# A change to a kernel

A Trainium2 kernel in Tile. Each change is traced through the code before it is run; then its result is given, and at the end why.

## The inputs

From the reference program:

~~~python
kernel_name = 'mk_conv_seq_d2_conv_nchw128_68a323'
~~~

The reference program's inputs, by name, type and shape:

~~~text
x: float32 [4, 128, 128, 128]
L0_conv_ln1_g: float32 [128]
L0_conv_ln1_b: float32 [128]
L0_conv_w_qkv: float32 [128, 384]
L0_conv_w_out: float32 [128, 128]
L0_conv_b_out: float32 [128]
L0_conv_ln2_g: float32 [128]
L0_conv_ln2_b: float32 [128]
L0_conv_w_p0: float32 [128, 256]
L0_conv_b_p0: float32 [256]
L0_conv_dw_k: float32 [256, 1, 5, 5]
L0_conv_bn_g: float32 [256]
L0_conv_bn_b: float32 [256]
L0_conv_w_p2: float32 [256, 128]
L0_conv_b_p2: float32 [128]
L1_conv_w1: float32 [128, 128, 3, 3]
L1_conv_w2: float32 [128, 128, 3, 3]
L1_conv_gamma1: float32 [128]
L1_conv_beta1: float32 [128]
L1_conv_gamma2: float32 [128]
L1_conv_beta2: float32 [128]
~~~

## The kernel

This version passes the check below. Parts that the changes do not touch are left out, as marked.

~~~python
from contextlib import ExitStack
import concourse.bass as bass
import concourse.tile as tile
from concourse import bass_isa, mybir
from concourse.masks import make_identity
from concourse._compat import with_exitstack
F32 = mybir.dt.float32
F8 = mybir.dt.float8e4
AF = mybir.ActivationFunctionType
ALU = mybir.AluOpType
AX = mybir.AxisListType
P = 128
HEADS = 4
HD = P // HEADS
RS = 16
STEP = RS - 2
NR = (P - RS) // STEP + 1
# ... lines 18 to 31 stand in the diff
def layers(
    ctx: ExitStack,
    tc: tile.TileContext,
    safe: bool,
    flag: bass.AP,
    x: bass.AP,
    ln1_g: bass.AP,
    ln1_b: bass.AP,
    w_qkv: bass.AP,
    w_out: bass.AP,
    b_out: bass.AP,
    ln2_g: bass.AP,
    ln2_b: bass.AP,
    w_p0: bass.AP,
    b_p0: bass.AP,
    dw_k: bass.AP,
    bn_g: bass.AP,
    bn_b: bass.AP,
    w_p2: bass.AP,
    b_p2: bass.AP,
    w1: bass.AP,
    w2: bass.AP,
    gamma1: bass.AP,
    beta1: bass.AP,
    gamma2: bass.AP,
    beta2: bass.AP,
    out: bass.AP,
):
    nc = tc.nc
    B = x.shape[0]
    PSUM = bass.MemoryType.PSUM
    tag = "s" if safe else "f"
    const = ctx.enter_context(tc.tile_pool(name=f"const_{tag}", bufs=1))
    dram = ctx.enter_context(
# ... lines 66 to 72 stand in the diff
        t = const.tile([P, n], F32, name=name)
        nc.sync.dma_start(out=t, in_=v.rearrange("(h p) -> p h", p=P))
        return t
    nc.scalar.preload_act_table_set("natural_log_exp_and_others")
    ident = const.tile([P, P], F32, name="ident")
    make_identity(nc, ident)
    avg = const.tile([P, P], F32, name="avg")
    nc.vector.memset(avg, 1.0 / P)
    center = const.tile([P, P], F32, name="center")
    nc.vector.tensor_scalar(center, ident, -1.0 / P, None, ALU.add)
    ones = const.tile([P, HD], F32, name="ones")
    nc.vector.memset(ones, 1.0)
    eps_t = const.tile([P, 1], F32, name="eps_t")
    nc.vector.memset(eps_t, LN_EPS)
    mhalf = const.tile([P, 2], F32, name="mhalf")
    nc.vector.memset(mhalf, -0.5)
    wqkv = const.tile([P, 3 * P], F32, name="wqkv")
    nc.sync.dma_start(out=wqkv, in_=w_qkv)
    g1, b1 = vector(ln1_g, "g1"), vector(ln1_b, "b1")
    wo = const.tile([P, P], F32, name="wo")
    nc.sync.dma_start(out=wo, in_=w_out)
    bo = vector(b_out, "bo")
    g2, b2 = vector(ln2_g, "g2"), vector(ln2_b, "b2")
# ... lines 96 to 103 stand in the diff
    bp2 = vector(b_p2, "bp2")
    ga1, be1 = vector(gamma1, "ga1"), vector(beta1, "be1")
    ga2, be2 = vector(gamma2, "ga2"), vector(beta2, "be2")
    with (
        tc.tile_pool(name=f"prep_{tag}", bufs=1) as prep,
        tc.tile_pool(name=f"ps_p_{tag}", bufs=1, space=PSUM) as ps_p,
    ):
        nc.vector.tensor_scalar(wqkv[:, :P], wqkv[:, :P], float(HD) ** -0.5, None, ALU.mult)
        pb = ps_p.tile([P, 8], F32, name="pb")
        qb = const.tile([P, 1], F32, name="qb")
        nc.tensor.matmul(pb[:, 0:1], wqkv[:, :P], b1, start=True, stop=True)
        nc.vector.tensor_copy(qb, pb[:, 0:1])
        bv = prep.tile([P, 1], F32, name="bv")
        nc.tensor.matmul(pb[:, 1:2], wqkv[:, 2 * P :], b1, start=True, stop=True)
        nc.vector.tensor_copy(bv, pb[:, 1:2])
        nc.tensor.matmul(pb[:, 2:3], wo, bv, start=True, stop=True)
        nc.vector.tensor_tensor(bo, pb[:, 2:3], bo, ALU.add)
        for h in range(2):
            nc.tensor.matmul(pb[:, 3 + h : 4 + h], wp0[:, h, :], b2, start=True, stop=True)
        nc.vector.tensor_tensor(bp0, pb[:, 3:5], bp0, ALU.add)
        nc.vector.tensor_scalar(wqkv, wqkv, g1, None, ALU.mult)
        nc.vector.tensor_scalar(wp0, wp0, g2, None, ALU.mult)
        if not safe:
            sq = prep.tile([P, 2 * P], F32, name="sq")
            nc.vector.tensor_tensor(sq, wqkv[:, : 2 * P], wqkv[:, : 2 * P], ALU.mult)
            all1 = prep.tile([P, P], F32, name="all1")
            nc.vector.memset(all1, 1.0)
            pn = ps_p.tile([P, 2 * P], F32, name="pn")
            nc.tensor.matmul(pn, all1, sq, start=True, stop=True)
            norm = prep.tile([P, 2 * HEADS], F32, name="norm")
            nc.vector.tensor_reduce(
                norm, pn.rearrange("p (h d) -> p h d", d=HD), AX.X, ALU.add
            )
            mask = prep.tile([P, HEADS], F32, name="mask")
            nc.vector.tensor_reduce(
                mask, ident.rearrange("p (h d) -> p h d", d=HD), AX.X, ALU.add
            )
            qb2 = prep.tile([P, 1], F32, name="qb2")
            nc.vector.tensor_tensor(qb2, qb, qb, ALU.mult)
            nc.vector.tensor_scalar(mask, mask, qb2, None, ALU.mult)
            pq = ps_p.tile([P, HEADS], F32, name="pq")
            nc.tensor.matmul(pq, all1, mask, start=True, stop=True)
            bound = prep.tile([P, HEADS], F32, name="bound")
            nc.vector.tensor_scalar(bound, norm[:, :HEADS], float(P), None, ALU.mult)
            nc.vector.tensor_tensor(bound, pq, bound, ALU.add)
            nc.vector.tensor_tensor(bound, bound, norm[:, HEADS:], ALU.mult)
            top = prep.tile([P, 1], F32, name="top")
            nc.vector.tensor_reduce(top, bound, AX.X, ALU.max)
            nc.vector.tensor_scalar(
                flag, top[0:1, :], MAX_SCORE**2 / (2.0 * P), None, ALU.is_ge
            )
    wq, kscale = [], []
    with tc.tile_pool(name=f"wprep_{tag}", bufs=2) as wprep:
        for n, w in enumerate((w1, w2)):
            wf = wprep.tile([P, 9 * P], F32, name="wf")
            nc.sync.dma_start(out=wf, in_=w)
            am = wprep.tile([P, 1], F32, name="am")
            nc.vector.tensor_reduce(am, wf, AX.X, ALU.max, apply_absolute_value=True)
            alpha = wprep.tile([P, 1], F32, name="alpha")
            nc.gpsimd.partition_all_reduce(alpha, am, P, bass_isa.ReduceOp.max)
            nc.vector.tensor_scalar(alpha, alpha, 1e-12, None, ALU.add)
            ks = const.tile([P, 1], F32, name=f"kscale{n}")
            nc.vector.tensor_scalar(ks, alpha, 1.0 / 105.0, None, ALU.mult)
            ra = wprep.tile([P, 1], F32, name="ra")
            nc.vector.reciprocal(ra, alpha)
            nc.vector.tensor_scalar(wf, wf, ra, 1.0, ALU.mult, ALU.min)
            nc.vector.tensor_scalar(wf, wf, -1.0, 7.0, ALU.max, ALU.mult)
            nc.vector.tensor_scalar(wf, wf, ROUND, None, ALU.add)
            q = const.tile([P, 9, P], F8, name=f"wq{n}")
            nc.vector.tensor_scalar(
                q.rearrange("p t o -> p (t o)"), wf, ROUND, None, ALU.subtract, saturate=False
# ... lines 175 to 201 stand in the diff
                pc = ps_m.tile([P, 512], F32, name="pm")
                nc.tensor.matmul(pc[:, :n], center, src(), start=True, stop=True)
                sq = work.tile([P, 512], F32, name="sq")
                nc.scalar.activation(sq[:, :n], pc[:, :n], AF.Square)
                held["pc"], held["sq"] = pc, sq
            def tail():
                pv = ps_m.tile([P, 512], F32, name="pm")
                nc.tensor.matmul(pv[:, :n], avg, held["sq"][:, :n], start=True, stop=True)
                rstd = work.tile([P, 512], F32, name="rstd")
                nc.scalar.activation(rstd[:, :n], pv[:, :n], AF.Ln, bias=eps_t)
                nc.scalar.activation(rstd[:, :n], rstd[:, :n], AF.Exp, scale=-0.5)
                nc.vector.tensor_tensor(dst(), held["pc"][:, :n], rstd[:, :n], ALU.mult)
            return [head, tail]
        def rows_of(t, r, n):
            return t[:, r : r + n, :].rearrange("p r c -> p (r c)")
# ... lines 217 to 227 stand in the diff
                qs[t] = yp.tile([P, RS, P], F32, name="q")
                if i:
                    nc.gpsimd.tensor_copy(rows_of(qs[t], 0, 2), rows_of(qs[t - 1], RS - 2, 2))
                for held, name in ((yr, "yr"), (kr, "kr")):
                    held[t] = yp.tile([P, NR, RS, RS], F32, name=name)
                    if i:
                        nc.gpsimd.tensor_copy(
# ... lines 235 to 247 stand in the diff
                        pm = ps_m.tile([P, 512], F32, name="pm")
                        nc.tensor.matmul(
                            pm[:, : n * P], wqkv[:, m * P : (m + 1) * P], xh[:, : n * P],
                            start=True, stop=True,
                        )
                        if m:
                            nc.scalar.copy(kr[t][:, :, r : r + n, :], windows(pm, n))
                        else:
                            nc.scalar.activation(
                                rows_of(qs[t], r, n), pm[:, : n * P], AF.Identity, bias=qb
                            )
                steps.append(project)
            return steps
        def post_steps(t):
            b, i = bands[t]
            last = i == NR - 1
            rows = RS if last else STEP
            def begin():
                o = ob[t]
                if i:
                    nc.gpsimd.tensor_tensor(o[:, 0:2, :], o[:, 0:2, :], ob[t - 1][:, RS - 2 :, :], ALU.add)
# ... lines 269 to 297 stand in the diff
                    )
                    held["xf"] = xf
                def xn(n=n, held=held):
# ... lines 301 to 366 stand in the diff
            S = {}
            def begin():
                ob[t] = op.tile([P, RS, P], F32, name="ob")
            def queries(j, hs, r=0, n=RS):
                return qs[t][hs, r : r + n, j * STEP : j * STEP + RS]
            def region(src, j):
                return src[t][:, j].rearrange("p r c -> p (r c)")
            def values_in(j):
                pv = ps_m.tile([P, 2, P], F32, name="pm")
                for c in range(2):
                    nc.tensor.matmul(
                        pv[:, c, :], region(yr, j)[:, c * P : (c + 1) * P], wqkv[:, 2 * P :], start=True, stop=True
                    )
                v = attn_t.tile([P, 2, P], F32, name="v")
                nc.scalar.copy(v, pv)
                S["v", j] = v
            def scores(j):
                sc = [ps_s.tile([P, 2, 2, NT], F32, name=f"sc{p}") for p in range(2)]
                for kc in range(2):
                    for h in range(HEADS):
                        hs = slice(h * HD, (h + 1) * HD)
                        nc.tensor.matmul(
                            sc[h // 2][:, h % 2, kc, :].rearrange("p (r c) -> p r c", c=RS),
                            region(kr, j)[hs, kc * P : (kc + 1) * P], queries(j, hs),
                            start=True, stop=True,
                        )
                S["pt", j] = []
                for p in range(2):
                    pt = att.tile([P, 2, 2, NT], F32, name="pt")
                    nc.scalar.activation(pt, sc[p], AF.Exp)
                    S["pt", j].append(pt)
            def scores_safe(j):
                S["pt", j] = [att.tile([P, 2, 2, NT], F32, name="pt") for p in range(2)]
                qt = attn_t.tile([P, NT], F32, name="rd")
                nc.vector.tensor_copy(
                    qt.rearrange("p (r c) -> p r c", c=RS), queries(j, slice(0, P))
                )
                for h in range(HEADS):
                    hs = slice(h * HD, (h + 1) * HD)
                    sc = ps_s.tile([P, 2, 2, NT], F32, name=f"sc{h % 2}")
                    for c in range(2):
                        nc.tensor.matmul(
                            sc[:, 0, c, :],
                            qt[hs, c * P : (c + 1) * P], region(kr, j)[hs],
                            start=True, stop=True,
                        )
                    nmax = small.tile([P, 2], F32, name="nmax")
                    nc.vector.tensor_reduce(nmax, sc[:, 0], AX.X, ALU.max, negate=True)
                    pr = attn_t.tile([P, 2, NT], F32, name="pr")
                    den = small.tile([P, 2], F32, name="den")
                    for c in range(2):
                        nc.scalar.activation(
                            pr[:, c, :], sc[:, 0, c, :], AF.Exp, bias=nmax[:, c : c + 1],
# ... lines 420 to 422 left out
                    for c in range(2):
                        nc.gpsimd.tensor_scalar(
                            pr[:, c, :], pr[:, c, :], den[:, c : c + 1], 1.0, ALU.mult, ALU.mult
                        )
                    for kc in range(2):
                        for c in range(2):
                            nc.tensor.transpose(
                                sc[:, 1, kc, c * P : (c + 1) * P], pr[:, c, kc * P : (kc + 1) * P], ident
                            )
                    nc.scalar.copy(S["pt", j][h // 2][:, h % 2], sc[:, 1])
            def values(j):
                pt, v = S.pop(("pt", j)), S.pop(("v", j))
                po = ps_o.tile([P, 2, NT], F32, name="po")
                for m in range(1 if safe else 2):
                    for kc in range(2):
                        for h in range(HEADS):
                            hs = slice(h * HD, (h + 1) * HD)
                            nc.tensor.matmul(
                                po[hs, m, :], ones if m else v[:, kc, hs], pt[h // 2][:, h % 2, kc, :],
                                start=(kc == 0), stop=(kc == 1),
                            )
                o, po_ = ob[t], po[:, 0, :].rearrange("p (r c) -> p r c", c=RS)
                new = o[:, :, j * STEP + 2 if j else 0 : j * STEP + RS]
                part = attn_t.tile([P, RS, 2], F32, name="part")
                if safe:
                    nc.vector.tensor_copy(new, po_[:, :, 2 if j else 0 :])
                    if j:
                        nc.vector.tensor_copy(part, po_[:, :, 0:2])
                else:
                    rd = attn_t.tile([P, NT], F32, name="rd")
                    nc.vector.reciprocal(rd, po[:, 1, :])
                    rd_ = rd.rearrange("p (r c) -> p r c", c=RS)
                    nc.vector.tensor_tensor(new, po_[:, :, 2 if j else 0 :], rd_[:, :, 2 if j else 0 :], ALU.mult)
                    if j:
                        nc.vector.tensor_tensor(part, po_[:, :, 0:2], rd_[:, :, 0:2], ALU.mult)
                if j:
                    seam = o[:, :, j * STEP : j * STEP + 2]
                    nc.gpsimd.tensor_tensor(seam, seam, part, ALU.add)
            steps = []
            for s in range(NR + 1):
                def one(s=s):
                    if s == 0:
                        begin()
                    if s < NR:
                        (scores_safe if safe else scores)(s)
                def two(s=s):
                    if s < NR:
                        values_in(s)
                    if s:
                        values(s - 1)
                steps += [one, two]
            return steps
        def interleave(main, *others):
            at = [0] * len(others)
            for n, step in enumerate(main):
                step()
                for m, other in enumerate(others):
                    upto = len(other) * (n + 1) // len(main)
                    for s in other[at[m] : upto]:
# ... lines 482 to 504 stand in the diff
        else:
            nc.vector.tensor_scalar(rs, var, ks, None, ALU.mult)
            nc.vector.tensor_scalar(rs, rs, ks, BN_EPS, ALU.mult, ALU.add)
        nc.gpsimd.tensor_tensor(rs, rs, mhalf[:, :n], ALU.pow)
        scale = const.tile([P, n], F32, name=f"scale{name}")
        nc.vector.tensor_tensor(scale, rs, gamma, ALU.mult)
        if ks is not None:
            nc.vector.tensor_scalar(scale, scale, ks, None, ALU.mult)
        shift = const.tile([P, n], F32, name=f"shift{name}")
# ... lines 514 to 520 stand in the diff
        q = pool.tile([P, QW, QW], F8, name=name)
        nc.gpsimd.memset(q[:, 0, :], 0.0)
        nc.gpsimd.memset(q[:, QW - 1, :], 0.0)
        nc.gpsimd.memset(q[:, 1 : QW - 1, 0:1], 0.0)
        nc.gpsimd.memset(q[:, 1 : QW - 1, QW - 1 :], 0.0)
        return q
    def conv3x3(q, w, k):
        pc = ps_c.tile([P, RB, P], F32, name="pc")
        for t in range(9):
            dy, dx = divmod(t, 3)
            nc.tensor.matmul(
                pc, w[:, t, :], q[:, k * RB + dy : k * RB + dy + RB, dx : dx + P],
                start=(t == 0), stop=(t == 8),
            )
        return pc
    def stats_of(st, n, pc):
        nc.vector.bn_stats(st[:, n, :], pc.rearrange("p r c -> p (r c)"))
    blocks = [(b, k) for b in range(B) for k in range(NBLK)]
    q1 = [padded(q1p, f"q1_{b}") for b in range(B)]
    with (
        tc.tile_pool(name="ld", bufs=3) as ld,
        tc.tile_pool(name="bw", bufs=2) as bw,
        tc.tile_pool(name="ps_b", bufs=2, space=PSUM) as ps_b,
    ):
        loaded = {}
        def load(n):
# ... lines 547 to 553 stand in the diff
        def first_stats(n):
            b, k = blocks[n]
            stats_of(st1, n, conv3x3(q1[b], wq[0], k))
        load(0)
        load(1)
        for n, (b, k) in enumerate(blocks):
            if n + 2 < len(blocks):
                load(n + 2)
            cv, xf = loaded.pop(n)
# ... lines 563 to 569 stand in the diff
            for h in range(2):
                nc.tensor.matmul(pb, wp2[:, h, :], ge[:, h, :], start=(h == 0), stop=(h == 1))
            y = ld.tile([P, RB * P], F32, name="y")
            nc.vector.scalar_tensor_tensor(y, pb, bp2, xf, ALU.add, ALU.add)
            nc.sync.dma_start(out=id_d[b][:, k * RB * P : (k + 1) * RB * P], in_=y)
            a = bw.tile([P, RB * P], F32, name="a")
            nc.gpsimd.tensor_scalar(a, y, 1.0, 0.0, ALU.min, ALU.max)
            nc.vector.tensor_scalar(a, a, 15.0, ROUND, ALU.mult, ALU.add)
            nc.vector.tensor_scalar(
                q1[b][:, 1 + k * RB : 1 + (k + 1) * RB, 1 : 1 + P],
                a.rearrange("p (r c) -> p r c", c=P), ROUND, None, ALU.subtract, saturate=False,
            )
            if k:
                first_stats(n - 1)
            if k == NBLK - 1:
                first_stats(n)
    sc1, sh1 = batchnorm([st1], 1, ga1, be1, kscale[0], "1")
    nc.vector.tensor_scalar(sc1, sc1, 15.0, None, ALU.mult)
    nc.vector.tensor_scalar(sh1, sh1, 15.0, None, ALU.mult)
    q2p = ctx.enter_context(tc.tile_pool(name="q2p", bufs=1))
    q2 = [padded(q2p, f"q2_{b}") for b in range(B)]
    ew = ctx.enter_context(tc.tile_pool(name="ew", bufs=3))
    for n, (b, k) in enumerate(blocks):
        pc = conv3x3(q1[b], wq[0], k)
        a = ew.tile([P, RB * P], F32, name="a")
        nc.scalar.activation(a, pc.rearrange("p r c -> p (r c)"), AF.Relu, bias=sh1, scale=sc1)
        nc.vector.tensor_scalar(a, a, 15.0, ROUND, ALU.min, ALU.add)
        nc.vector.tensor_scalar(
            q2[b][:, 1 + k * RB : 1 + (k + 1) * RB, 1 : 1 + P],
            a.rearrange("p (r c) -> p r c", c=P), ROUND, None, ALU.subtract, saturate=False,
        )
        if k:
            stats_of(st2, n - 1, conv3x3(q2[b], wq[1], k - 1))
        if k == NBLK - 1:
            stats_of(st2, n, conv3x3(q2[b], wq[1], k))
    sc2, sh2 = batchnorm([st2], 1, ga2, be2, kscale[1], "2")
    idt = {}
    def load_id(n):
        b, k = blocks[n]
        t = ew.tile([P, RB * P], F32, name="idt")
        nc.sync.dma_start(out=t, in_=id_d[b][:, k * RB * P : (k + 1) * RB * P])
        idt[n] = t
    load_id(0)
    load_id(1)
    for n, (b, k) in enumerate(blocks):
        if n + 2 < len(blocks):
            load_id(n + 2)
        pc = conv3x3(q2[b], wq[1], k)
        z = ew.tile([P, RB * P], F32, name="z")
        nc.scalar.activation(z, pc.rearrange("p r c -> p (r c)"), AF.Identity, bias=sh2, scale=sc2)
        nc.vector.tensor_tensor(z, z, idt.pop(n), ALU.add)
        nc.sync.dma_start(
            out=out[b, :, k * RB : (k + 1) * RB, :].rearrange("c r w -> c (r w)"), in_=z
        )
def conv_seq_kernel(tc: tile.TileContext, *args: bass.AP):
    nc = tc.nc
    with tc.tile_pool(name="flag", bufs=1) as fp:
        flag = fp.tile([1, 1], mybir.dt.int32, name="flag")
        layers(tc, False, flag, *args)
# ... lines 629 to 639 stand in the diff
    "L0_conv_bn_g", "L0_conv_bn_b", "L0_conv_w_p2", "L0_conv_b_p2", "L1_conv_w1", "L1_conv_w2",
    "L1_conv_gamma1", "L1_conv_beta1", "L1_conv_gamma2", "L1_conv_beta2",
]
def kernel(**inputs):
    import numpy as _np
    import concourse.bacc as _bacc
    import concourse.tile as _tile
    from concourse import mybir as _mybir
    from concourse.bass_utils import run_bass_kernel_spmd as _run
    nc = _bacc.Bacc("TRN2", target_bir_lowering=False, num_devices=1)
    arrays, args = {}, []
    for name in _INS:
        a = _np.asarray(inputs[name])
        if name in ("L1_conv_w1", "L1_conv_w2"):
            o, i = a.shape[:2]
            a = a.transpose(1, 2, 3, 0).reshape(i, 9 * o)
        a = _np.ascontiguousarray(a)
        arrays[f"in_{name}_dram"] = a
        args.append(nc.dram_tensor(f"in_{name}_dram", a.shape, _mybir.dt.from_np(a.dtype), kind="ExternalInput").ap())
    args.append(nc.dram_tensor("out_0_dram", tuple(inputs["x"].shape), _mybir.dt.float32, kind="ExternalOutput").ap())
    with _tile.TileContext(nc) as tc:
        conv_seq_kernel(tc, *args)
    r = _run(nc, [arrays], core_ids=[0])
    return r.results[0]["out_0_dram"]
~~~

## The check

Each version is built for the chip and then run in the instruction-level simulator with its race detector on. The run must end, and the outputs must be finite and agree with the reference within bounds. A version can fail by a data race, a semaphore race, a deadlock, NaN or inf, wrong values, a read of memory that it has not written, or a refusal by the build. The simulator fills memory that was never written with NaN and refuses most reads of bytes that still belong to an earlier tile. Tile gives a tile its slot at its first write; tiles of one tag take their slots in the order in which the code first writes them, while other ready work may be reordered; a deadlock over slots is found when the kernel is built.

## Change 1, to the kernel above

~~~diff
--- before.py
+++ after.py
@@ -18,14 +18,17 @@
 NT = RS * RS
 RB = 4
 NBLK = P // RB
-PADW = P + 4
 QW = P + 2
 LN_EPS = 1e-5
 BN_EPS = 1e-5
 ROUND = 12582912.0
 N_TAPS = 25
-PE_TAPS = 6
 MAX_SCORE = 64.0
+NU = 2
+UR = P // NU
+GR = 16
+CW = P // 2 + 2
+NCK = 8
 def row_chunks(start, stop, n=RB):
     return [(r, min(n, stop - r)) for r in range(start, stop, n)]
 @with_exitstack
@@ -66,7 +69,12 @@
         tc.tile_pool(name=f"dram_{tag}", bufs=1, space=bass.MemoryType.DRAM)
     )
     xf_d = [dram.tile([P, P * P], F32, name=f"xf_d{b}") for b in range(B)]
-    cv_d = [dram.tile([P, 2, P * P], F32, name=f"cv_d{b}") for b in range(B)]
+    y2_d = [
+        [dram.tile([UR + 4, 2, 2 * P, CW], F32, name=f"y2_d{b}{u}") for u in range(NU)]
+        for b in range(B)
+    ]
+    cv_d = [dram.tile([P // GR, 2 * P, GR * P], F32, name=f"cv_d{b}") for b in range(B)]
+    dw_d = dram.tile([NCK, P, 16 * 3 * 32], F32, name="dw_d")
     id_d = [dram.tile([P, P * P], F32, name=f"id_d{b}") for b in range(B)]
     def vector(v, name):
         n = v.shape[0] // P
@@ -96,8 +104,6 @@
     wp0 = const.tile([P, 2, P], F32, name="wp0")
     nc.sync.dma_start(out=wp0, in_=w_p0.rearrange("p (h m) -> p h m", h=2))
     bp0 = vector(b_p0, "bp0")
-    dwk = const.tile([P, 2, N_TAPS], F32, name="dwk")
-    nc.sync.dma_start(out=dwk, in_=dw_k.rearrange("(h p) o i j -> p h (o i j)", p=P))
     bng, bnb = vector(bn_g, "bng"), vector(bn_b, "bnb")
     wp2 = const.tile([P, 2, P], F32, name="wp2")
     nc.sync.dma_start(out=wp2, in_=w_p2.rearrange("(h p) m -> p h m", p=P))
@@ -175,27 +181,68 @@
             )
             wq.append(q)
             kscale.append(ks)
+    quad = const.tile([P, HEADS], F32, name="quad")
+    nc.vector.tensor_reduce(quad, ident.rearrange("p (q d) -> p q d", d=32), AX.X, ALU.add)
+    with (
+        tc.tile_pool(name=f"dwp_{tag}", bufs=1) as dwp,
+        tc.tile_pool(name=f"ps_w_{tag}", bufs=4, space=PSUM) as ps_w,
+    ):
+        zero = dwp.tile([P, 2 * 2 * 2 * CW], F32, name="zero")
+        nc.gpsimd.memset(zero, 0.0)
+        for b in range(B):
+            for d in (y2_d[b][0][0:2], y2_d[b][NU - 1][UR + 2 :]):
+                nc.sync.dma_start(
+                    out=d.rearrange("r e c x -> (r e c x)").rearrange("(p n) -> p n", p=P), in_=zero
+                )
+        dwk = dwp.tile([P, 2, N_TAPS], F32, name="dwk")
+        nc.sync.dma_start(out=dwk, in_=dw_k.rearrange("(h p) o i j -> p h (o i j)", p=P))
+        pk = ps_w.tile([P, 2 * P], F32, name="pw")
+        for h in range(2):
+            nc.tensor.transpose(pk[:N_TAPS, h * P : (h + 1) * P], dwk[:, h, :], ident)
+        taps = dwp.tile([N_TAPS, 2 * P], F32, name="taps")
+        nc.vector.tensor_copy(taps, pk[:N_TAPS])
+        pick = dwp.tile([N_TAPS, 35, 7], F32, name="pick")
+        nc.gpsimd.memset(pick, 0.0)
+        for k in range(N_TAPS):
+            dy, dx = divmod(k, 5)
+            nc.vector.tensor_copy(pick[:, dy + 15, dx + 1 : dx + 2], ident[:N_TAPS, k : k + 1])
+        wst = dwp.tile([P, NCK, 16, 3, 32], F32, name="wst")
+        ms = [dwp.tile([N_TAPS, 2, 32, 2], F32, name=f"m{n}") for n in range(4)]
+        for m in ms:
+            nc.gpsimd.memset(m, 0.0)
+        for n in range(3 * 32):
+            s, ro, eo = n // 32, n % 32 // 2, n % 2
+            m = ms[n % 4]
+            for half in range(2):
+                nc.vector.tensor_copy(
+                    m[:, half, : GR + 4, :],
+                    pick[:, 15 - ro : 15 - ro + GR + 4, 2 * s - eo + 1 : 2 * s - eo + 3],
+                )
+            pw = ps_w.tile([P, 2 * P], F32, name="pw")
+            nc.tensor.matmul(pw, m.rearrange("t a r e -> t (a r e)"), taps, start=True, stop=True)
+            for half in range(2):
+                hs = slice(64 * half, 64 * half + 64)
+                o = wst[hs, :, :, s, 2 * ro + eo]
+                i_ = pw[hs].rearrange("p (k a c) -> p k a c", k=NCK, a=2)[:, :, half, :]
+                if half:
+                    nc.scalar.copy(o, i_)
+                else:
+                    nc.vector.tensor_copy(o, i_)
+        for k in range(NCK):
+            nc.sync.dma_start(out=dw_d[k], in_=wst[:, k].rearrange("p c s m -> p (c s m)"))
     bands = [(b, i) for b in range(B) for i in range(NR)]
-    n_stat0 = B * sum(len(conv_rows_chunks(i)) for i in range(NR))
-    st0 = const.tile([P, 2, n_stat0, 6], F32, name="st0")
-    st1 = const.tile([P, B * NBLK, 6], F32, name="st1")
-    st2 = const.tile([P, B * NBLK, 6], F32, name="st2")
+    units = [(b, u) for b in range(B) for u in range(NU)]
+    st0 = const.tile([P, NCK, 2, 4, len(units), 6], F32, name="st0")
     with ExitStack() as actx:
         pool = lambda name, bufs, **k: actx.enter_context(
             tc.tile_pool(name=f"{name}_{tag}", bufs=bufs, **k)
         )
-        dgp = pool("dgp", 1)
-        xp, yp, op = pool("xp", 3), pool("yp", 2), pool("op", 2)
-        y2p, accp = pool("y2p", 2), pool("accp", 2)
+        xp, rp, yp, op = pool("xp", 3), pool("rp", 2), pool("yp", 2), pool("op", 2)
+        y2p, up, cp = pool("y2p", 2), pool("up", 2), pool("cp", 2)
         work, att, attn_t = pool("work", 2), pool("att", 2 if safe else 3), pool("attn_t", 2 if safe else 3)
         small = pool("small", 6)
         ps_s, ps_o, ps_m = (pool(n, k, space=PSUM) for n, k in (("ps_s", 1), ("ps_o", 1), ("ps_m", 3)))
-        diag = dgp.tile([P, 2, PE_TAPS, P], F32, name="diag")
-        for h in range(2):
-            for t in range(PE_TAPS):
-                nc.vector.tensor_scalar(diag[:, h, t, :], ident, dwk[:, h, t : t + 1], None, ALU.mult)
-        xb, yr, qs, kr, ob, y2 = {}, {}, {}, {}, {}, {}
-        stat_at = [0]
+        xb, yr, qs, kr, ob = {}, {}, {}, {}, {}
         def normalise(src, n, dst):
             held = {}
             def head():
@@ -217,11 +264,24 @@
         def windows(a, n):
             a = a[:, : n * P]
             return bass.AP(a.tensor, a.offset, [a.ap[0], [STEP, NR], [P, n], [1, RS]])
-        def load_band(t):
+        def load_rows(pool, name, t, r, n):
             b, i = bands[t]
-            xt = xp.tile([P, RS, P], F32, name="xt")
-            nc.sync.dma_start(out=xt, in_=x[b, :, i * STEP : i * STEP + RS, :])
-            xb[t] = xt
+            xt = pool.tile([P, 512], F32, name=name)
+            nc.sync.dma_start(
+                out=xt[:, : n * P].rearrange("p (r c) -> p r c", c=P),
+                in_=x[b, :, i * STEP + r : i * STEP + r + n, :],
+            )
+            return xt
+        def row_blocks(t):
+            return row_chunks(0 if bands[t][1] == 0 else 2, RS)
+        def load_ahead(t, r):
+            blocks = row_blocks(t)
+            at = [r_ for r_, _ in blocks].index(r) + 2
+            if at < len(blocks):
+                xb[t, blocks[at][0]] = load_rows(xp, "xt", t, *blocks[at])
+            elif t + 1 < len(bands):
+                nxt = row_blocks(t + 1)[at - len(blocks)]
+                xb[t + 1, nxt[0]] = load_rows(xp, "xt", t + 1, *nxt)
         def ln1_steps(t):
             b, i = bands[t]
             def begin():
@@ -235,13 +295,14 @@
                             held[t][:, :, 0:2, :], held[t - 1][:, :, RS - 2 :, :]
                         )
             steps = [begin]
-            for r, n in row_chunks(0 if i == 0 else 2, RS):
+            for r, n in row_blocks(t):
                 held = {}
                 def xn(n=n, held=held):
                     held["xn"] = work.tile([P, 512], F32, name="xn")
                     return held["xn"][:, : n * P]
-                steps += normalise(lambda r=r, n=n: rows_of(xb[t], r, n), n * P, xn)
+                steps += normalise(lambda r=r, n=n: xb.pop((t, r))[:, : n * P], n * P, xn)
                 def project(r=r, n=n, held=held):
+                    load_ahead(t, r)
                     xh = held["xn"]
                     nc.gpsimd.tensor_copy(yr[t][:, :, r : r + n, :], windows(xh, n))
                     for m in range(2):
@@ -269,29 +330,16 @@
                     nc.gpsimd.tensor_scalar(o[:, 0:2, :], o[:, 0:2, :], 0.5, 1.0, ALU.mult, ALU.mult)
                 seam = o[:, :rows, STEP : STEP * NR].rearrange("p r (j c) -> p r j c", c=STEP)[:, :, :, 0:2]
                 nc.gpsimd.tensor_scalar(seam, seam, 0.5, 1.0, ALU.mult, ALU.mult)
-                y2[t] = []
-                for h in range(2):
-                    y = y2p.tile([P, RS + 6, PADW], F32, name=f"y2_{h}")
-                    nc.gpsimd.memset(y[:, :, 0:2], 0.0)
-                    nc.gpsimd.memset(y[:, :, PADW - 2 :], 0.0)
-                    if i == 0:
-                        nc.gpsimd.memset(y[:, 2:4, 2 : 2 + P], 0.0)
-                    else:
-                        nc.gpsimd.tensor_copy(
-                            y[:, 0:4, 2 : 2 + P], y2[t - 1][h][:, STEP : STEP + 4, 2 : 2 + P]
-                        )
-                    if last:
-                        nc.gpsimd.memset(y[:, RS + 4 :, 2 : 2 + P], 0.0)
-                    y2[t].append(y)
             steps = [begin]
             for r, n in row_chunks(0, rows):
                 held = {}
                 def project(r=r, n=n, held=held):
                     pm = ps_m.tile([P, 512], F32, name="pm")
                     nc.tensor.matmul(pm[:, : n * P], wo, rows_of(ob[t], r, n), start=True, stop=True)
+                    xr = load_rows(rp, "xr", t, r, n)
                     xf = work.tile([P, 512], F32, name="xf")
                     nc.vector.scalar_tensor_tensor(
-                        xf[:, : n * P], pm[:, : n * P], bo, rows_of(xb[t], r, n), ALU.add, ALU.add
+                        xf[:, : n * P], pm[:, : n * P], bo, xr[:, : n * P], ALU.add, ALU.add
                     )
                     nc.sync.dma_start(
                         out=xf_d[b][:, (i * STEP + r) * P : (i * STEP + r + n) * P], in_=xf[:, : n * P]
@@ -301,66 +349,94 @@
                     held["xn"] = work.tile([P, 512], F32, name="xn")
                     return held["xn"][:, : n * P]
                 def p0(r=r, n=n, held=held):
+                    row = i * STEP + r
                     for h in range(2):
                         pm = ps_m.tile([P, 512], F32, name="pm")
                         nc.tensor.matmul(
                             pm[:, : n * P], wp0[:, h, :], held["xn"][:, : n * P], start=True, stop=True
                         )
+                        y = y2p.tile([P, RB, 2, CW], F32, name=f"y2_{h}")
+                        nc.gpsimd.memset(y[:, :, :, 0:1], 0.0)
+                        nc.gpsimd.memset(y[:, :, :, CW - 1 :], 0.0)
                         nc.scalar.activation(
-                            y2[t][h][:, 4 + r : 4 + r + n, 2 : 2 + P],
-                            pm[:, : n * P].rearrange("p (r c) -> p r c", c=P),
+                            y[:, :n, :, 1 : CW - 1],
+                            pm[:, : n * P].rearrange("p (r c e) -> p r e c", r=n, e=2),
                             AF.Identity, bias=bp0[:, h : h + 1],
                         )
+                        for u in range(NU):
+                            a, z = max(row, u * UR - 2), min(row + n, (u + 1) * UR + 2)
+                            if a < z:
+                                nc.sync.dma_start(
+                                    out=y2_d[b][u][
+                                        a - u * UR + 2 : z - u * UR + 2, :, h * P : (h + 1) * P, :
+                                    ].rearrange("r e p x -> p (r e) x"),
+                                    in_=y[:, a - row : z - row].rearrange("p r e x -> p (r e) x"),
+                                )
                 steps.append(project)
                 steps += normalise(lambda n=n, held=held: held["xf"][:, : n * P], n * P, xn)
                 steps.append(p0)
             return steps
-        def conv_steps(t):
-            b, i = bands[t]
-            r0, r1 = conv_rows(i)
-            off = 2 - STEP * i
-            steps = []
-            def tap(h, k, r, n):
-                dy, dx = divmod(k, 5)
-                return y2[t][h][:, r + off + dy : r + off + dy + n, dx : dx + P]
-            for g, gn in row_chunks(r0, r1, 2 * RB):
-                for h in range(2):
-                    held = {}
-                    chunks = row_chunks(g, g + gn)
-                    def first(h=h, g=g, chunks=chunks, held=held):
-                        held["acc"] = accp.tile([P, 2 * RB, P], F32, name="acc")
-                        for r, n in chunks:
-                            pm = ps_m.tile([P, RB, P], F32, name="pm")
-                            for k in range(PE_TAPS):
+        def conv_steps(n):
+            b, u = units[n]
+            steps, U = [], {}
+            def load(k):
+                ut = up.tile([P, 4, 16, CW], F32, name="u")
+                wt = up.tile([P, 16, 3, 32], F32, name="w")
+                nc.sync.dma_start(out=wt.rearrange("p c s m -> p (c s m)"), in_=dw_d[k])
+                for half in range(2):
+                    ch = 32 * k + 16 * half
+                    for a, z in ((0, GR), (GR, GR + 4)):
+                        nc.sync.dma_start(
+                            out=ut[64 * half + 2 * a : 64 * half + 2 * z].rearrange(
+                                "p g c x -> p g (c x)"
+                            ),
+                            in_=bass.AP(
+                                y2_d[b][u].tensor,
+                                y2_d[b][u][a, 0, ch, 0:1].offset,
+                                [[2 * P * CW, 2 * (z - a)], [GR * 2 * 2 * P * CW, 4], [1, 16 * CW]],
+                            ),
+                        )
+                U[k] = ut, wt
+            def pair(k, jj):
+                ut, wt = U[k]
+                pc = [ps_m.tile([P, 2, 256], F32, name="pm") for _ in range(2)]
+                for j in range(2):
+                    for s in range(3):
+                        for half in range(2):
+                            hs = slice(64 * half, 64 * half + 2 * GR + 8)
+                            for q in range(4):
+                                c = 8 * jj + 4 * j + q
                                 nc.tensor.matmul(
-                                    pm[:, :n, :], diag[:, h, k, :], tap(h, k, r, n),
-                                    start=(k == 0), stop=(k == PE_TAPS - 1),
+                                    pc[half][32 * q : 32 * q + 32, j, :].rearrange(
+                                        "p (g x) -> p g x", g=4
+                                    ),
+                                    wt[hs, c, s, :], ut[hs, :, c, s : s + 64],
+                                    start=(s == 0), stop=(s == 2),
                                 )
-                            nc.vector.scalar_tensor_tensor(
-                                held["acc"][:, r - g : r - g + n, :], tap(h, PE_TAPS, r, n),
-                                dwk[:, h, PE_TAPS : PE_TAPS + 1], pm[:, :n, :], ALU.mult, ALU.add,
-                            )
-                    def more(k, h=h, g=g, gn=gn, held=held):
-                        a = held["acc"][:, :gn, :]
-                        nc.vector.scalar_tensor_tensor(
-                            a, tap(h, k, g, gn), dwk[:, h, k : k + 1], a, ALU.mult, ALU.add
-                        )
-                    def finish(h=h, g=g, gn=gn, chunks=chunks, held=held):
-                        a = held["acc"]
-                        for n_, (r, n) in enumerate(chunks):
-                            nc.vector.bn_stats(
-                                st0[:, h, stat_at[0] + n_, :], rows_of(a, r - g, n)
-                            )
+                for half in range(2):
+                    cv = cp.tile([P, 2, 4, 64], F32, name=f"c{half}")
+                    nc.scalar.copy(cv.rearrange("p j g x -> p (j g x)"), pc[half].rearrange("p j n -> p (j n)"))
+                    for j in range(2):
+                        nc.vector.bn_stats(
+                            st0[:, k, half, 2 * jj + j, n, :], cv[:, j].rearrange("p g x -> p (g x)")
+                        )
+                        ch = 32 * k + 16 * half + 8 * jj + 4 * j
                         nc.sync.dma_start(
-                            out=cv_d[b][:, h, g * P : (g + gn) * P], in_=rows_of(a, 0, gn)
-                        )
-                        if h:
-                            stat_at[0] += len(chunks)
-                    steps.append(first)
-                    rest = list(range(PE_TAPS + 1, N_TAPS))
-                    for a in range(0, len(rest), 2):
-                        steps.append(lambda ks=rest[a : a + 2], more=more: [more(k) for k in ks])
-                    steps.append(finish)
+                            out=bass.AP(
+                                cv_d[b].tensor,
+                                cv_d[b][4 * u, ch, 0:1].offset,
+                                [[64, P], [2 * P * GR * P, 4], [1, 64]],
+                            ),
+                            in_=cv[:, j],
+                        )
+            for k in range(NCK):
+                def one(k=k):
+                    if k == 0:
+                        load(0)
+                    if k + 1 < NCK:
+                        load(k + 1)
+                    pair(k, 0)
+                steps += [one, lambda k=k: pair(k, 1)]
             return steps
         def attention(t):
             b, i = bands[t]
@@ -482,23 +558,35 @@
                         s()
                     at[m] = upto
         T = len(bands)
-        load_band(0)
+        todo, done = [], 0
+        for n_, blk in enumerate(row_blocks(0)[:2]):
+            xb[0, blk[0]] = load_rows(xp, "xt", 0, *blk)
         for s in ln1_steps(0):
             s()
         for t in range(T):
-            if t + 1 < T:
-                load_band(t + 1)
             side = post_steps(t - 1) if t >= 1 else []
             side += ln1_steps(t + 1) if t + 1 < T else []
-            interleave(attention(t), side, conv_steps(t - 2) if t >= 2 else [])
-        interleave(post_steps(T - 1), conv_steps(T - 2))
-        for s in conv_steps(T - 1):
+            conv = []
+            if t >= 2:
+                b, i = bands[t - 2]
+                if i == 4:
+                    todo += conv_steps(2 * b)
+                    share = -(-len(todo) // 4)
+                elif i == NR - 1:
+                    todo += conv_steps(2 * b + 1)
+                    share = -(-len(todo) // 5)
+                if todo:
+                    conv, todo = todo[:share], todo[share:]
+            interleave(attention(t), side, conv)
+        interleave(post_steps(T - 1), todo)
+        for s in conv_steps(len(units) - 1):
             s()
     def batchnorm(stats, n, gamma, beta, ks, name):
         mv = const.tile([P, n, 2], F32, name=f"mv{name}")
         for h in range(n):
             nc.vector.bn_aggr(mv[:, h, :], stats[h].rearrange("p c s -> p (c s)"))
-        mean, var = mv[:, :, 0], mv[:, :, 1]
+        return affine(mv[:, :, 0], mv[:, :, 1], n, gamma, beta, ks, name)
+    def affine(mean, var, n, gamma, beta, ks, name):
         rs = const.tile([P, n], F32, name=f"rs{name}")
         if ks is None:
             nc.vector.tensor_scalar(rs, var, BN_EPS, None, ALU.add)
@@ -514,7 +602,39 @@
         nc.vector.tensor_tensor(shift, mean, scale, ALU.mult)
         nc.vector.tensor_tensor(shift, beta, shift, ALU.subtract)
         return scale, shift
-    sc0, sh0 = batchnorm([st0[:, h] for h in range(2)], 2, bng, bnb, None, "0")
+    mv0 = const.tile([P, 2, 2], F32, name="mv0")
+    with (
+        tc.tile_pool(name=f"bn0_{tag}", bufs=1) as bn0,
+        tc.tile_pool(name=f"ps_q_{tag}", bufs=1, space=PSUM) as ps_q,
+    ):
+        nk = NCK * 2 * 4
+        mv = bn0.tile([P, 2, nk], F32, name="mvp")
+        flat = st0.rearrange("p k a j n s -> p (k a j) (n s)")
+        for k in range(nk):
+            nc.vector.bn_aggr(mv[:, :, k], flat[:, k, :])
+        sq = bn0.tile([P, nk], F32, name="sqp")
+        nc.vector.tensor_tensor(sq, mv[:, 0, :], mv[:, 0, :], ALU.mult)
+        nc.vector.tensor_tensor(mv[:, 1, :], mv[:, 1, :], sq, ALU.add)
+        all1 = bn0.tile([P, 1], F32, name="all1")
+        nc.vector.memset(all1, 1.0 / 32)
+        pq = ps_q.tile([P, 2, 2], F32, name="pq")
+        for m in range(2):
+            ex = bn0.tile([P, nk, 4], F32, name=f"ex{m}")
+            for q in range(4):
+                nc.vector.tensor_scalar(ex[:, :, q], mv[:, m, :], quad[:, q : q + 1], None, ALU.mult)
+            for h in range(2):
+                nc.tensor.matmul(
+                    pq[:, m, h : h + 1],
+                    ex.rearrange("p k q -> p (k q)")[:, h * P : (h + 1) * P], all1,
+                    start=True, stop=True,
+                )
+        nc.vector.tensor_copy(mv0, pq)
+        sq0 = bn0.tile([P, 2], F32, name="sq0")
+        nc.vector.tensor_tensor(sq0, mv0[:, 0, :], mv0[:, 0, :], ALU.mult)
+        nc.vector.tensor_tensor(mv0[:, 1, :], mv0[:, 1, :], sq0, ALU.subtract)
+    sc0, sh0 = affine(mv0[:, 0, :], mv0[:, 1, :], 2, bng, bnb, None, "0")
+    st1 = const.tile([P, B * NBLK, 6], F32, name="st1")
+    st2 = const.tile([P, B * NBLK, 6], F32, name="st2")
     q1p = ctx.enter_context(tc.tile_pool(name="q1p", bufs=1))
     ps_c = ctx.enter_context(tc.tile_pool(name="ps_c", bufs=4, space=PSUM))
     def padded(pool, name):
@@ -547,7 +667,12 @@
             b, k = blocks[n]
             px = slice(k * RB * P, (k + 1) * RB * P)
             cv = ld.tile([P, 2, RB * P], F32, name="cv")
-            nc.sync.dma_start(out=cv, in_=cv_d[b][:, :, px])
+            nc.sync.dma_start(
+                out=cv,
+                in_=cv_d[b][k // 4].rearrange("(h p) n -> p h n", p=P)[
+                    :, :, k % 4 * RB * P : (k % 4 + 1) * RB * P
+                ],
+            )
             xf = ld.tile([P, RB * P], F32, name="xfl")
             nc.sync.dma_start(out=xf, in_=xf_d[b][:, px])
             loaded[n] = cv, xf
@@ -563,7 +688,9 @@
             ge = bw.tile([P, 2, RB * P], F32, name="ge")
             for h in range(2):
                 nc.scalar.activation(
-                    ge[:, h, :], cv[:, h, :], AF.Gelu, bias=sh0[:, h : h + 1], scale=sc0[:, h : h + 1]
+                    ge[:, h, :].rearrange("p (r c e) -> p r e c", r=RB, e=2),
+                    cv[:, h, :].rearrange("p (r e c) -> p r e c", r=RB, e=2),
+                    AF.Gelu, bias=sh0[:, h : h + 1], scale=sc0[:, h : h + 1],
                 )
             nc.scalar.activation(ge, ge, AF.Gelu)
             pb = ps_b.tile([P, RB * P], F32, name="pb")
@@ -629,11 +756,6 @@
         large = nc.values_load(flag[0:1, 0:1])
         with tc.If(large > 0):
             layers(tc, True, flag, *args)
-def conv_rows(i):
-    return (0 if i == 0 else STEP * i - 2), (P if i == NR - 1 else STEP * (i + 1) - 2)
-def conv_rows_chunks(i):
-    r0, r1 = conv_rows(i)
-    return [c for g, gn in row_chunks(r0, r1, 2 * RB) for c in row_chunks(g, g + gn)]
 _INS = [
     "x", "L0_conv_ln1_g", "L0_conv_ln1_b", "L0_conv_w_qkv", "L0_conv_w_out", "L0_conv_b_out",
     "L0_conv_ln2_g", "L0_conv_ln2_b", "L0_conv_w_p0", "L0_conv_b_p0", "L0_conv_dw_k",
~~~

### Trace

1. Hunks in the diff's order.
 - Constants: `NU=2`, `UR=64`, `GR=16`, `CW=66`, `NCK=8`; `PADW` and `PE_TAPS` go.
 - DRAM: `y2_d[b][u]` is [68,2,256,66], `cv_d[b]` is [8,256,2048], `dw_d` is [8,128,1536].
 - `dwk` moves from `const` into `dwp`.
 - New preparation: `quad`, `zero`, `pick`, `ms`, `wst`, and PSUM tag `pw` (4 buffers).
 - `st0` is reshaped; pools `rp`, `up`, `cp` come, `dgp` and `accp` go.
 - x is loaded by row blocks (`xt`, `xr`).
 - `p0` stages `y2_h` and stores it in `y2_d`.
 - `conv_steps` runs on TensorE through pairs of `pm` tiles.
 - The schedule uses `todo` and `share`.
 - Statistics go through `mv0`, `ex`, `pq`, then `affine`.
 - The `cv` load and the Gelu views change.

2. Zero borders. `zero` holds 528 elements per partition, 67584 in all. Two rows of `y2_d` are 2*2*256*66 = 67584. Rows 0:2 of unit 0 and 66:68 of unit 1 are covered.

3. Tap weights. The transposes write `pk[:25]` at columns 0:128 and 128:256, one bank. Both use start semantics and neither accumulates, so the second clearing of bits loses nothing. `pick[:, dy+15, dx+1]` is one at tap k. For ro=15, eo=1, s=0, `m` takes rows 0:20 and columns 0:2; for ro=0, eo=0, s=2, rows 15:35 and columns 5:7. Both are within [35,7]. So m[r,e] selects dy=r-ro and dx=2s+e-eo, as column 2(X+s-1)+e against output 2X+eo requires. Rows 20:32 stay zero from the memset. The matmul has K=25, M=128, N=256, and every partition of `pw` is written.

4. The copies take `pw` as (k a c) with a=half: 8 by 16 values into `wst[hs,:,:,s,2*ro+eo]`. All 3*32 values of (s, ro, eo) occur, so `wst` is full before `dw_d` is stored. Could VectorE and ScalarE collide in the `pw` bank? Partitions 0:64 and 64:128 are different quadrants, which the Trainium skill (PSUM page) says may be accessed together. `ms[n % 4]` is a tracked tile, so its rewriting waits for its matmul.

5. x loading. Band 0 has blocks 0,4,8,12; two are loaded first. `project(0)` loads block 8, `project(4)` block 12, `project(8)` the next band's first, (2,4). A later band has (2,4),(6,4),(10,4),(14,2), also four, so `at - len(blocks)` is 0 or 1. Each key is popped once, by `head`; `tail` never calls `src`. At most two tiles are ahead plus one in use, against three buffers. The residual uses its own `xr`, loaded just before its read. At the final band nothing further is loaded.

6. `p0` writes. `y` is [128,4,2,66]; columns 0 and 65 are memset, and 1:65 come from `(r c e) -> p r e c`, 64 per parity. Row 56 with n=4 goes to unit 0 local 58:62. Band 4's chunk starting at row 60 goes to unit 0 local 62:66 and its rows 62:64 to unit 1 local 0:2. Unit 0 ends with row 65 at local 67; unit 1 ends with row 127 at local 65. No unit row or padding column stays unwritten. The (r e) merge is legal, since the r stride is twice the e stride.

7. Are those rows written, in code order, before `conv_steps` reads them? Unit 0 starts when `bands[t-2]` has i=4; post of that band ran in the previous iteration and covers rows up to 69, above the needed 65. Unit 1 starts at i=8, rows up to 127. In the last batch unit 0 gets 4 steps at each of i=4,5,6, and the remaining 4 go to `interleave(post_steps(T - 1), todo)`. The last unit runs after that. In other batches each unit's 16 steps empty in four iterations, before the next trigger.

8. Hand-made load. Partition stride 2*P*CW = 16896 is the e stride, and 2*(z-a) steps walk (r,e). The g stride is 16 rows. For a=16, g=3 the last row is 19+48=67, inside 68. Partitions 0:40 and 64:104 are filled. The matmuls read exactly `64*half : 64*half+40`, so the unwritten 40:64 are not touched. The AP names the DRAM tile's tensor, as `windows` does for SBUF, so dependencies follow the tensor.

9. Matmul legality and banks. K=40 starts at 0 or 64, M=32 at 32q; both are permitted tile positions. Do different row tiles share a bank? Half 0 writes only `pc[0]` and half 1 only `pc[1]`, each a full 2 KiB bank. Bits: for one quadrant, j=0 runs s=0,1,2 to its end before j=1's start clears them. Groups of other q lie in other quadrants. All 512 columns and 128 partitions are filled before `scalar.copy`.

10. PSUM slots. `sc0` and `sc1` take 2 banks each, `po` 1, `pm` 3: eight. A `pair` may fall between `head` and `tail`, with `held["pc"]` alive. Then three `pm` tiles are live; the pair's two are freed by their copies, which need nothing later, and `pv` takes one. Is a strict rotation implied? Slots come from a free pool, so the still-held slot need not be the one reused. `values_in` and `project` hold theirs only within a step. `up` has two slots for k and k+1, with k-1 finished in code order.

11. SBUF. `u` and `w` cost 46080 bytes, `y2_h` 8448, `cp` 8192, `rp` 4096, `xp` 6144: 72960. Removed were `xt` 24576, `y2_h` 46464, `acc` 8192, `diag` 6144: 85376. The phase shrinks by more than the extra of `st0`, 12288 bytes in all for B=4. Preparation's 48 KiB `wst` lives alone.

12. Output layout. Partition 32q+2ro+eo has stride 64, so q steps 2048, one channel. Block k reads group k//4 at (k%4)*512; the Gelu views turn (r e c) into (r c e). Channel numbering agrees: 32k+16half+8jj+4j+q = 4*flat+q.

13. Statistics. `bn_stats` sees 256 elements; `bn_aggr` merges all units of a partition. Counts are equal, so averaging mean and var+mean² over 32 partitions with `quad` and 1/32, then subtracting mean², is correct. `ex` slices are 128 channels by h, and `pq` columns are finished groups of one matmul each. The output `mv[:, :, k]` has step 64 elements; VectorE takes a strided pattern. `affine` gets [P,2] operands as before.

14. Weighing. No certain fault was found. The riskiest new access is the raw-AP read of `y2_d` by `load`. Its bounds close at row 67, and its order closes by the i==4 and i==8 triggers over tracked DRAM tiles. Second is the pair of row tiles, closed by `pc[half]`. What remains is builder acceptance of the 40-row tile and the strided `bn_aggr` output. The forecast is a pass.

Verdict before the run: it passes the check (chance of passing: 83 in 100).

### Result

The version passed the check. It also gave the right result on a Trainium2 chip.

## Why change 1 passed

A near version read memory that it had not written, or went out of bounds:

~~~text
RuntimeError: Attempt to read data for sbuf tensor m_304 (id: 61) accessed memory that's potentially conflicting with
  - m_272 (line 213, id: 57)
~~~

From that version to this one:

~~~diff
--- before.py
+++ after.py
@@ -186,5 +186,4 @@
     with (
         tc.tile_pool(name=f"dwp_{tag}", bufs=1) as dwp,
-        tc.tile_pool(name=f"dwm_{tag}", bufs=4) as dwm,
         tc.tile_pool(name=f"ps_w_{tag}", bufs=4, space=PSUM) as ps_w,
     ):
@@ -209,9 +208,10 @@
             nc.vector.tensor_copy(pick[:, dy + 15, dx + 1 : dx + 2], ident[:N_TAPS, k : k + 1])
         wst = dwp.tile([P, NCK, 16, 3, 32], F32, name="wst")
+        ms = [dwp.tile([N_TAPS, 2, 32, 2], F32, name=f"m{n}") for n in range(4)]
+        for m in ms:
+            nc.gpsimd.memset(m, 0.0)
         for n in range(3 * 32):
             s, ro, eo = n // 32, n % 32 // 2, n % 2
-            m = dwm.tile([N_TAPS, 2, 32, 2], F32, name="m")
-            if n < 4:
-                nc.gpsimd.memset(m, 0.0)
+            m = ms[n % 4]
             for half in range(2):
                 nc.vector.tensor_copy(
~~~

The riskiest spot is the operand of the tap matmul. `m` has 32 rows per half, but the copies write only `m[:, half, : GR + 4, :]`, 20 rows. The matmul reads all of them through `m.rearrange("t a r e -> t (a r e)")`, so rows 20 to 31 must hold values written under the same tile's name. Here `ms = [dwp.tile(...) for n in range(4)]` makes four lasting tiles, each memset once in full. `m = ms[n % 4]` names the same tile again, and every later pass rewrites the same 20 rows.

The near version called `dwm.tile(...)` on each of the 96 trips and memset only `if n < 4`. From n = 4 each call is a new tile in a slot used before, and its rows 20 to 31 still belong to the earlier tile. The message names the pair `m_304` and `m_272`; the reader is likely the fifth trip's matmul. The deciding rule, from the check's statement and the message, is that bytes of a reused slot still belong to the earlier tile until the new tile of the same tag writes them. What a chip would read there in the near version: not run.

The trace in hindsight. The forecast was right. Step 3 decided it: "Rows 20:32 stay zero from the memset" closes the near version's fault, and step 4 adds that `ms[n % 4]` is a tracked tile. Step 11 is false in "`wst` lives alone": `dwp` also holds `zero` (2112 bytes per partition), `pick` (980), four `m` tiles (2048 together), `dwk` and `taps`, beside `const`. Its other sums recount: 72960 against 85376, and 12288 for `st0` with B=4. Step 10 rested on a free pool of slots. The result settles the doubts of step 14, the 40-row operand and the strided `bn_aggr` output, in the simulator and on the chip.

To carry over. When a padded operand is zeroed only on the first trips of a loop, check whether later trips reuse the same tile object or call `tile()` again; the simulator refuses most reads of a new tile's bytes that were not written under its own name.
